# A change to a kernel

A Trainium2 kernel in raw Bass. Each change is traced through the code before it is run; then its result is given, and at the end why.

## The inputs

From the reference program:

~~~python
kernel_name = 'mk_decoder_preln_d1_seqx_r4_ad7e61'
~~~

The reference program's inputs, by name, type and shape:

~~~text
x: float32 [8, 256, 512]
ctx_2048: float32 [8, 256, 512]
L0_attn_Wq: float32 [512, 512]
L0_attn_bq: float32 [512]
L0_attn_Wk: float32 [512, 512]
L0_attn_bk: float32 [512]
L0_attn_Wv: float32 [512, 512]
L0_attn_bv: float32 [512]
L0_attn_Wo: float32 [512, 512]
L0_attn_bo: float32 [512]
L0_xattn_ssm_kernel: float32 [32, 512]
L0_xattn_D: float32 [32]
L0_ffn_Wr: float32 [512, 12]
L0_ffn_br: float32 [12]
L0_ffn_w1: float32 [12, 512, 1280]
L0_ffn_b1: float32 [12, 1280]
L0_ffn_w2: float32 [12, 1280, 512]
L0_ffn_b2: float32 [12, 512]
L0_ffn_Wp1: float32 [512, 256]
L0_ffn_bp1: float32 [256]
L0_ffn_Wp2: float32 [256, 1]
L0_ffn_bp2: float32 [1]
~~~

## The kernel

This version passes the check below. Parts that the changes do not touch are left out, as marked.

~~~python
from contextlib import ExitStack
import concourse.bass as bass
from concourse import mybir
F32 = mybir.dt.float32
F32R = mybir.dt.float32r
I32 = mybir.dt.int32
BF16 = mybir.dt.bfloat16
U32 = mybir.dt.uint32
ACT = mybir.ActivationFunctionType
ALU = mybir.AluOpType
AX_X = mybir.AxisListType.X
P = 128
B, S, D = 8, 256, 512
KD = D // P
TPB = S // P
NT = B * TPB
HEADS = 16
HD = D // HEADS
START, RECENT = 26, 64
NK = START + RECENT
SCALE = float(HD) ** -0.5
EPS = 1e-5
SH = 32
CH = 8
LB = D // P
# ... lines 26 to 34 left out
GROUP = 4
NKV = 4
QE = 2 * CH
KPAD = 640
# ... lines 39 to 44 left out
WS = KD * FF + KF * D
WC = 512
# ... lines 47 to 50 left out
WQ = WS // NPART
# ... lines 52 to 55 left out
C_IOTA = C_ONE + P
C_ROPE = C_IOTA + P
# ... lines 58 to 60 left out
HALVES = 2
BH = B // HALVES
C_GRP = C_TRASH + 1
NCONST = C_GRP + 2 * BH - 1
def view(ap, off, dims):
    return bass.AP(tensor=ap.tensor, offset=ap.offset + off, ap=[ap.ap[0]] + [list(d) for d in dims])
def bc(ap, n):
    return bass.AP(tensor=ap.tensor, offset=ap.offset, ap=[list(d) for d in ap.ap] + [[0, n]])
class Steps:
    def __init__(self, eng, sem, base=0):
        self.eng, self.sem, self.base, self.n = eng, sem, base, 0
    def do(self, ins):
        self.n += 1
        ins.then_inc(self.sem, 1)
        self.eng.wait_ge(self.sem, self.base + self.n)
def attention(nc, xs, cst, x, wqT, wkT, wvT, woT, bq, bk, bv, bo, consts, qe, taps, diag, kpad):
    with ExitStack() as ctx:
        def sb(name, shape, dt=F32):
            return ctx.enter_context(nc.sbuf_tensor(name, shape, dt))
        def psum(name, shape):
# ... lines 81 to 98 stand in the diff
        mx = sb("mx", [P, HEADS])
        nmx = sb("nmx", [P, TPB, HEADS])
        pm = sb("pm", [P, TPB, HEADS * NK])
# ... lines 102 to 108 stand in the diff
        rstd1 = sb("rstd1", [P, TPB])
        power = sb("power", [P, NT])
        turn = sb("turn_a", [P, 1])
        xn1 = sb("xn1", [P, TPB, D])
        dd = sb("dd", [SH, 1])
        kp = pT[0:SH, 0:KPAD]
        bank = psum("bank", [P, 8, 512])
        ps_t = bank[:, 0]
        ps_o = bank[:, 1].rearrange("p (k n) -> p k n", k=KD)
        ps_p = bank[:, 2:4]
        ps_s = bank[:, 4:8]
        X_PARTS = ((0, 1), (1, 2), (2, 4), (4, B))
        x_in = [sem(f"x_in{i}") for i in range(len(X_PARTS))]
        c_in, wq_in, wk_in, wv_in, wo_in, b_in = (sem(n) for n in ("c_in", "wq_in", "wk_in", "wv_in", "wo_in", "b_in"))
# ... lines 123 to 128 stand in the diff
        qkv_done = sem("qkv_done")
        wo_done = sem("wo_done")
        p_evac = sem("p_evac")
        roped = sem("roped")
        s_done = sem("s_done")
# ... lines 134 to 140 left out
        o_evac = sem("o_evac")
        dve_step = sem("dve_step")
        pool_step = sem("pool_step")
# ... lines 144 to 152 left out
        taps_in, pad_zero, pad_ready, pad_out = (sem(n) for n in ("taps_in", "pad_zero", "pad_ready", "pad_out"))
        def t_xt(b, t):
            return (t, 5 + t)[b] if isinstance(b, int) and b < 2 else 7 * b - 4 + t
        def t_qk(b, j):
            if isinstance(b, int) and b < 2:
                return 5 * b + 2 + j
            return 7 * b + (-1, 0, 2)[j]
        def t_nt(b, t):
            if not isinstance(b, int) or b < B - 2:
                return 7 * b + (12, 15)[t]
            return 7 * B - 4 + 2 * (b - B + 2) + t
        def p_qkv(b, j):
            return 4 + 6 * (b - 1) + (0, 1, 2, 4)[j] if not isinstance(b, int) or b else j
# ... lines 166 to 171 stand in the diff
        @block.sync
        def _(sp):
            xt = x.rearrange("b (t p) d -> p (b t) d", p=P)
# ... lines 175 to 194 stand in the diff
        @block.scalar
        def _(act):
            act.dma_start(cst[:], consts).then_inc(c_in, 16)
            act.wait_ge(c_in, 16)
            for t, src in ((bias_q, bq), (bias_k, bk), (bias_v, bv), (bias_o, bo)):
                act.dma_start(t[:], src.partition_broadcast(P)).then_inc(b_in, 16)
            act.sem_inc(pt_evac, 1)
            act.sem_inc(o_evac, 1)
# ... lines 203 to 214 stand in the diff
                evac(qkt_done, 3 * b + 3, kT[:], ps_t[:].rearrange("p (k n) -> p k n", k=KD)[:, :, 0:NK])
            def exps(b, t, halves=(0, 1), at=4):
                for f in halves:
                    act.wait_ge(nmx_ready, 4 * b + 2 * t + f + 1)
                    for s in range(8 * f, 8 * f + 8):
                        last = nc.scalar.activation(pm[:, t, s * NK:(s + 1) * NK],
                                                    bank[:, at + s // 4, (s % 4) * NK:(s % 4 + 1) * NK], ACT.Exp,
# ... lines 222 to 224 left out
            def evac_pt(b, t):
                for f in range(2):
                    act.wait_ge(pt_done, 4 * b + 2 * t + f + 1)
                    nc.scalar.activation(view(pT[:], f * 8 * P, [[4 * P, 2], [1, 4 * P]]),
                                         ps_s[0:NK, 2 * f:2 * f + 2], ACT.Copy).then_inc(pt_evac, 1)
            def evac_n(b):
                act.wait_ge(nt_done, 2 * b + 1)
# ... lines 232 to 238 stand in the diff
                exps(b, 0)
                evac_pt(b, 0)
                if late:
                    evac_n(b - 1)
                evac_o(b, 0)
# ... lines 244 to 246 left out
                if not last:
                    evac_q(b + 1, 1)
                evac_pt(b, 1)
                if not last:
                    evac_k(b + 1)
# ... lines 252 to 261 stand in the diff
            batch(0, False, True, False)
            with act.Fori(1, B - 2) as b:
                batch(b, True, True, False)
            batch(B - 2, True, False, False)
            b = B - 1
# ... lines 267 to 271 left out
            evac_n(b - 1)
            evac_o(b, 1)
            evac_n(b)
        @block.gpsimd
        def _(pool):
# ... lines 277 to 287 stand in the diff
                    return view(a, k, [[HD, HEADS], [2, HD // 2]])
                def full(a):
                    return view(a, 0, [[HD, HEADS], [2, HD // 2], [1, 2]])
                nc.gpsimd.tensor_tensor(pair(rs[0:n], 0), pair(src, 1), sin, ALU.mult)
                nc.gpsimd.tensor_tensor(pair(rs[0:n], 1), pair(src, 0), sin, ALU.mult)
                steps.do(nc.gpsimd.tensor_tensor(full(rc[0:n]), full(src), cos, ALU.mult))
                nc.gpsimd.tensor_tensor(pair(out, 0), pair(rc[0:n], 0), pair(rs[0:n], 0), ALU.subtract)
                nc.gpsimd.tensor_tensor(pair(out, 1), pair(rc[0:n], 1), pair(rs[0:n], 1), ALU.add)\
                    .then_inc(roped, 1)
                pool.wait_ge(roped, roped_index(b, j) + 1)
            def roped_index(b, j):
                return 3 * b + j
            def inverse_std(b):
                pool.wait_ge(var1_ready, b + 1)
                nc.gpsimd.tensor_tensor(rstd1[:], rstd1[:], power[:, 0:TPB], ALU.pow).then_inc(rstd1_ready, 1)
            def batch(b, late, last):
# ... lines 304 to 310 stand in the diff
            nc.gpsimd.memset(power[:], -0.5).then_inc(power_ready, 1)
            pool.wait_ge(power_ready, 1)
            def first_std(n, lo, hi):
                pool.wait_ge(var_ready, n + 1)
                r = rstd[:, lo:hi]
                nc.gpsimd.tensor_tensor(r, r, power[:, lo:hi], ALU.pow).then_inc(std_ready, 1)
# ... lines 317 to 327 stand in the diff
            inverse_std(B - 1)
        @block.vector
        def _(dve):
            steps = Steps(dve, dve_step)
            def stats_of(i):
                dve.wait_ge(x_in[i], 16)
                for n in range(TPB * X_PARTS[i][0], TPB * X_PARTS[i][1]):
                    nc.vector.bn_stats(stats[:, n], xs[:, n]).then_inc(stats_done, 1)
            def variance_of(lo, hi):
                dve.wait_ge(stats_done, hi)
                for n in range(lo, hi):
                    nc.vector.bn_aggr(mv[:, n], stats[:, n]).then_inc(aggr_done, 1)
                dve.wait_ge(aggr_done, hi)
                nc.vector.tensor_scalar(rstd[:, lo:hi], mv[:, lo:hi, 1], EPS, None, ALU.add).then_inc(var_ready, 1)
            def settle():
                nc.vector.tensor_tensor(turn[:], bias_o[:, 0:1], bias_o[:, 0:1], ALU.add)
            def normalise(b, t):
                if not isinstance(b, int) or b:
                    dve.wait_ge(xt_done, 2 * b + t - 1)
                i = 2 * b + t
                nc.vector.tensor_scalar(xn[:, t], xs[:, i], mv[:, i, 0:1], rstd[:, bass.ds(i, 1)],
                                        ALU.subtract, ALU.mult).then_inc(xn_ready, 1)
            def add_bias(b, j, bank):
                dve.wait_ge(qkv_done, 4 * b + j + 1)
# ... lines 352 to 363 stand in the diff
                    sc = view(bank[:], (at + 2 * f) * 512, [[512, 2], [NK, 4], [1, NK]])
                    steps.do(nc.vector.tensor_reduce(view(mx[:], 8 * f, [[4, 2], [1, 4]]), sc, AX_X, ALU.max))
                    nc.vector.tensor_scalar(nmx[:, t, 8 * f:8 * f + 8], mx[:, 8 * f:8 * f + 8], -SCALE, None,
                                            ALU.mult).then_inc(nmx_ready, 1)
            def softmax_sum(b, t, steps, halves=(0, 1)):
                for f in halves:
                    dve.wait_ge(exp_done, 4 * b + 2 * t + f + 1)
                    probs = view(half(pm, t, f), 0, [[NK, 8], [1, NK]])
                    d, rd = den[:, t, 8 * f:8 * f + 8], rden[:, t, 8 * f:8 * f + 8]
                    steps.do(nc.vector.reciprocal(rd, d))
                    nc.vector.tensor_tensor(probs, probs, bc(rd, NK), ALU.mult).then_inc(p_ready, 1)
            def residual(b, t, last, steps):
                dve.wait_ge(wo_done, 2 * b + t + 1)
                i = 2 * b + t
                bank = (bank_wo_last if last else bank_wo)[t]
                ins = nc.vector.tensor_tensor(yo[:], ps_p[:, bank], bias_o[:], ALU.add)
                ins.then_inc(p_evac, 1)
                dve.wait_ge(p_evac, p_wo(b, t, last) + 1)
                steps.do(nc.vector.tensor_tensor(xs[:, i], xs[:, i], yo[:], ALU.add))
                settle()
                nc.vector.bn_stats(stats1[:, t], xs[:, i]).then_inc(stats1_done, 1)
            def variance(b):
                dve.wait_ge(stats1_done, TPB * b + TPB)
                settle()
                for t in range(TPB):
                    nc.vector.bn_aggr(mv1[:, t], stats1[:, t]).then_inc(aggr1_done, 1)
                dve.wait_ge(aggr1_done, TPB * b + TPB)
                nc.vector.tensor_scalar(rstd1[:], mv1[:, :, 1], EPS, None, ALU.add).then_inc(var1_ready, 1)
            def normalise_1(b):
                dve.wait_ge(rstd1_ready, b + 1)
                if not isinstance(b, int) or b:
                    dve.wait_ge(nt_done, TPB * b)
                for t in range(TPB):
                    nc.vector.tensor_scalar(xn1[:, t], xs[:, TPB * b + t], mv1[:, t, 0:1], rstd1[:, t:t + 1],
                                            ALU.subtract, ALU.mult).then_inc(xn1_ready, 1)
            def evac_n(b):
                dve.wait_ge(nt_done, TPB * b + TPB)
# ... lines 401 to 406 stand in the diff
                if late:
                    variance(b - 1)
                softmax_sum(b, 0, steps)
                if not last:
                    add_bias(b + 1, 0, bank_qkv[0])
                    add_bias(b + 1, 1, bank_qkv[1])
                if late:
                    normalise_1(b - 1)
# ... lines 415 to 451 stand in the diff
            assert loop.n == per_batch, loop.n
            tail = Steps(dve, dve_step, base=steps.n + per_batch * (B - 2))
            batch(B - 2, True, False, False, tail)
            def take_pt(f):
                dve.wait_ge(pt_done, 4 * B - 1 + f)
                if f == 0:
                    dve.wait_ge(pv_done, 2 * B - 1)
                nc.vector.tensor_copy(view(pT[:], f * 8 * P, [[4 * P, 2], [1, 4 * P]]), ps_s[0:NK, 2 * f:2 * f + 2])\
                    .then_inc(pt_evac_last, 1)
            b = B - 1
            softmax_top(b, 0, tail)
            softmax_top(b, 1, tail, 0)
            variance(b - 1)
            softmax_sum(b, 0, tail)
# ... lines 466 to 475 stand in the diff
            evac_n(B - 1)
        @block.tensor
        def _(pe):
            pe.wait_ge(c_in, 16)
            ident = cst[:, C_ID:C_ID + P]
            def free_t(idx):
                if not isinstance(idx, int) or idx:
                    pe.wait_ge(t_evac, idx)
            def free_p(idx):
                if not isinstance(idx, int) or idx > 1:
                    pe.wait_ge(p_evac, idx - 1)
            def transposes(idx, done, src, rows):
                free_t(idx)
                for k in range(KD):
                    last = nc.tensor.transpose(ps_t[:, k * P:k * P + rows], src[0:rows, k * P:(k + 1) * P],
                                               ident[0:rows, 0:rows])
                last.then_inc(done, 1)
            def x_t(b, t):
                pe.wait_ge(xn_ready, 2 * b + t + 1)
# ... lines 495 to 522 stand in the diff
                if free is None:
                    pe.wait_ge(pt_evac, 4 * b + 2 * t + 1)
                else:
                    free()
                for k in range(KD):
                    for g in range(4):
                        last = nc.tensor.matmul(bank[:, at + g, k * NK:(k + 1) * NK],
                                                qT[g * HD:(g + 1) * HD, t, k], kT[g * HD:(g + 1) * HD, k],
                                                start=True, stop=True)
                last.then_inc(s_done, 1)
            def p_t(b, t, f):
                pe.wait_ge(p_ready, 4 * b + 2 * t + f + 1)
                for h in range(8 * f, 8 * f + 8):
                    last = nc.tensor.transpose(ps_s[0:NK, h // 4, (h % 4) * P:(h % 4 + 1) * P],
                                               pm[:, t, h * NK:(h + 1) * NK], ident)
                last.then_inc(pt_done, 1)
            def p_v(b, t, last=False):
# ... lines 540 to 543 left out
                if t == 0:
                    pe.wait_ge(p_evac, 4 + 6 * b)
                pe.wait_ge(o_evac, 2 * b + t + 1)
                for k in range(KD):
                    for g in range(4):
                        head, at = 4 * k + g, (4 * g + k) * P
                        last = nc.tensor.matmul(ps_o[g * HD:(g + 1) * HD, k], vv[:, head * HD:(head + 1) * HD],
                                                pT[:, at:at + P], start=True, stop=True)
# ... lines 552 to 557 stand in the diff
                    project(b + 1, 1, bank_qkv[1])
                p_t(b, 0, 0)
                p_t(b, 0, 1)
                if not last:
                    project(b + 1, 2, bank_qkv[2])
                if late:
# ... lines 564 to 566 left out
                if not last:
                    qk_t(b + 1, 0)
                w_o(b, 0, last)
                if not last:
                    qk_t(b + 1, 1)
# ... lines 572 to 576 left out
                p_t(b, 1, 1)
                if not last:
                    qk_t(b + 1, 2)
                p_v(b, 1)
                if x_next:
                    x_t(b + 2, 0)
# ... lines 583 to 599 stand in the diff
            batch(B - 2, True, False, False)
            def four_banks_free():
                pe.wait_ge(t_evac, t_qk(B - 1, 2) + 1)
                pe.wait_ge(p_evac, p_wo(B - 2, 1, False) + 1)
                pe.wait_ge(o_evac, 2 * B - 1)
# ... lines 605 to 623 left out
def convolution(nc, xs, cst, qe, res, ctx_rev, kpad, prob, wr, br, b1, b1_sb, x2d, xnd, acc):
    with ExitStack() as ctx:
        def sb(name, shape, dt=F32):
            return ctx.enter_context(nc.sbuf_tensor(name, shape, dt))
        def sem(name):
            return ctx.enter_context(nc.semaphore(name))
# ... lines 630 to 644 left out
        xT = sb("xT_c", [P, B, KD * P])
# ... lines 646 to 648 left out
        ps = ctx.enter_context(nc.psum_tensor("ps_b", [P, 8, 512], F32))
# ... lines 650 to 731 left out
        def _(pool):
            def multiply(h):
# ... lines 734 to 744 left out
                nc.gpsimd.tensor_tensor(
                    view(kv[:, buf], 0, [[NPAIR, LB * B], [ND - 1, CH], [1, ND - 1]]),
                    view(c, 0, [[CE, LB * B], [1, CH], [0, ND - 1]]),
                    view(c, 0, [[CE, LB * B], [1, CH], [1, ND - 1]]), ALU.mult).then_inc(kv_ready, 1)
            def inverse_std(n):
                pool.wait_ge(aggr, n + 1)
                r = rstd[:, n:n + 1]
                nc.gpsimd.tensor_scalar(r, mv[:, n, 1:2], EPS, None, ALU.add).then_inc(scaled, 1)
# ... lines 753 to 756 left out
                nc.gpsimd.tensor_tensor(m, mv[:, n, 0:1], r, ALU.mult).then_inc(scaled, 1)
                pool.wait_ge(scaled, 2 * n + 2)
                nc.gpsimd.tensor_scalar(m, m, -1.0, None, ALU.mult).then_inc(nmr_ready, 1)
# ... lines 760 to 775 left out
        def _(act):
# ... lines 777 to 812 left out
            def evac_sums(n):
# ... lines 814 to 818 left out
                nc.scalar.activation(split_row(added[:]), gap_view(0), ACT.Copy).then_inc(added_ready, 1)
            def evac_lt(g):
# ... lines 821 to 823 left out
                nc.scalar.activation(lT[:], lt[:, 0:P], ACT.Copy).then_inc(lt_evac, 1)
# ... lines 825 to 854 left out
        def _(pe):
# ... lines 856 to 877 left out
            def sum_t(n):
# ... lines 879 to 883 left out
                for l in range(LB):
                    at = (l * B + b) * S + t * P
                    last = nc.tensor.transpose(sums_slot(n, l), res[:, at:at + P], ident)
                last.then_inc(rt_done, 1)
            def x_t(n):
                pe.wait_ge(xn_ready, n + 1)
                free_banks(HALF + 7 + 2 * n if n < IN_TURNED else SH)
                if n > IN_TURNED + 1:
                    pe.wait_ge(xt_evac, n - 1)
                for k in range(KD):
                    last = nc.tensor.transpose(turned_slot(n, k), xn[:, n % 2, k * P:(k + 1) * P], ident)
                last.then_inc(xt_done, 1)
# ... lines 896 to 943 left out
        def _(dve):
            v = nc.vector
            def contract(h):
# ... lines 947 to 961 left out
                v.tensor_reduce(view(res[:], h * CH, [[S, LB * B], [1, CH]]),
                                view(o, 0, [lb_o, [CH, CH], [1, CH]]), AX_X, ALU.add).then_inc(res_ready, 1)
                dve.wait_ge(res_ready, h + 1)
            def add_conv(n):
                x2 = xs[:, token_tile(n)]
                if n < IN_SUMS:
                    dve.wait_ge(added_ready, n + 1)
                    v.tensor_tensor(x2, x2, added[:], ALU.add).then_inc(x2_ready, 1)
                else:
                    dve.wait_ge(rt_done, n + 1)
                    v.tensor_tensor(x2, x2, ps[:, n % 2], ALU.add).then_inc(x2_ready, 1)
# ... lines 973 to 976 left out
            def take_logits(g):
                dve.wait_ge(logit_done, g + 1)
                first = token_tile(GROUP * g)
                v.tensor_tensor(view(prob[:], first * E, [[TPB * E, GROUP], [1, E]]),
                                view(lg, 0, [[HD, GROUP], [1, E]]),
                                view(br_sb[:], 0, [[0, GROUP], [1, E]]), ALU.add).then_inc(logit_read, 1)
# ... lines 983 to 1002 left out
def route(nc, cst, prob, w_hi, w_lo, split_done, wcat, b2, b2_sb, b2_in, b2_ready, xnd, first, tabs):
    gidx, sidx, wt, eid, tstart_i, wexp = tabs
    gi, xg, gi_ready, g_in = first
    with ExitStack() as ctx:
        def sb(name, shape, dt=F32):
            return ctx.enter_context(nc.sbuf_tensor(name, shape, dt))
        def psum(name, shape):
            return ctx.enter_context(nc.psum_tensor(name, shape, F32))
        def sem(name):
            return ctx.enter_context(nc.semaphore(name))
# ... lines 1013 to 1029 left out
        PLACE, TILE = NT * P, NT * COLS
# ... lines 1031 to 1047 left out
        def value_hot(k):
            at = 2 * PLACE + (k % 2) * 2 * TILE
# ... lines 1050 to 1061 left out
        def _(act):
# ... lines 1063 to 1065 left out
            def upper(q):
                act.wait_ge(w_in[q], 16)
                nc.scalar.activation(w_hi[:, 0, q * WQ:(q + 1) * WQ], w_lo[:, 0, q * WQ:(q + 1) * WQ].bitcast(F32),
                                     ACT.Copy).then_inc(cast, 1)
            nc.scalar.activation(up_h[:], cst[:, C_UP:C_UP + P], ACT.Copy).then_inc(ones_ready, 1)
            nc.scalar.activation(one_h[:], cst[:, C_ONE:C_ONE + P], ACT.Copy).then_inc(ones_ready, 1)
# ... lines 1072 to 1110 left out
        def _(dve):
            v = nc.vector
            steps = Steps(dve, dve_step)
            do = steps.do
            def lower(q):
                dve.wait_ge(cast, q + 1)
                raw = w_lo[:, 0, q * WQ:(q + 1) * WQ]
# ... lines 1118 to 1121 left out
            v.tensor_tensor(ex[:], prob[:], bc(mx, E), ALU.subtract).then_inc(exp_in, 1)
# ... lines 1123 to 1137 left out
            v.tensor_tensor(ex[:], prob[:], bc(den, E), ALU.subtract).then_inc(exp_in, 1)
            do(v.tensor_scalar(sel[:], rank[:], float(TOPK), None, ALU.is_lt))
            v.tensor_reduce(total[:, 0], sel[:].rearrange("p t e -> p e t"), AX_X, ALU.add).then_inc(sel_ready, 1)
# ... lines 1141 to 1145 left out
            v.tensor_reduce(total[:, 1], ew[:].rearrange("p t e -> p e t"), AX_X, ALU.add).then_inc(ew_ready, 1)
# ... lines 1147 to 1150 left out
            full = view(work[:], 0, [[NT, E], [1, NT]])
# ... lines 1152 to 1154 left out
            pair = view(work[:], 0, [[E, E], [1, E]])
# ... lines 1156 to 1181 left out
            for k in range(TOPK):
# ... lines 1183 to 1193 left out
                v.tensor_tensor(oa[:, :, 1], in_tile, bc(iota_h[:, 0:NT], COLS), ALU.mult).then_inc(hot_ready, 1)
# ... lines 1195 to 1220 left out
            v.tensor_scalar(b2_sb[:, 0], b2_sb[:, 0], wexp[:, 0:1], None, ALU.mult).then_inc(b2_ready, 1)
def experts(nc, cst, w_hi, w_lo, stage, stage_in, split_done, wcat, b2, b2_sb, b2_in, b2_ready, b1_sb, xnd, x2d, x2,
# ... lines 1223 to 1226 left out
    with ExitStack() as ctx:
        def sb(name, shape, dt=F32):
            return ctx.enter_context(nc.sbuf_tensor(name, shape, dt))
        def psum(name, shape):
            return ctx.enter_context(nc.psum_tensor(name, shape, F32))
        def sem(name):
            return ctx.enter_context(nc.semaphore(name))
# ... lines 1234 to 1238 left out
        xh = sb("xh", [P, KD * P], F32R)
        xl = sb("xl", [P, KD * P], F32R)
# ... lines 1241 to 1246 left out
        ps_t = psum("ps_td", [P, 3, 512])
# ... lines 1248 to 1251 left out
        xh_ready = sem("xh_ready")
# ... lines 1253 to 1264 left out
        w_rounded = sem("w_rounded")
# ... lines 1266 to 1269 left out
        def _(sp):
            def load(e, slot):
                n = first_tile(sp, e - 1, 1)
                row = sp.snap(e * D) if not isinstance(e, int) else e * D
                for c in range(NCHUNK):
                    at = sp.snap(e * (P * WS) + c * WC)
# ... lines 1276 to 1289 left out
            for h in range(HALVES):
                part = slice(h * NT // HALVES, (h + 1) * NT // HALVES)
                sp.dma_start(x2[:, part], x2t[:, part]).then_inc(x2_in, 16)
            for dst, src in end_small:
                sp.dma_start(dst, src).then_inc(small_in, 16)
            sp.wait_ge(added, 16 * NTILE)
            sums = acc.rearrange("(t p) d -> p t d", p=P)
            for b in range(B):
                sp.dma_start(o[:, TPB * b:TPB * (b + 1)], sums[:, TPB * b:TPB * (b + 1)]).then_inc(o_in[b], 16)
        @block.vector
        def _(dve):
            def split(e, c):
                n = e * NCHUNK + c
                at = (e % 2) * WS + c * WC
                hi, lo = (view(w[:], at, [[1, WC]]) for w in (w_hi, w_lo))
                dve.wait_ge(stage_in[c % NSTAGE], (e - 1) * (16 * NCHUNK // NSTAGE) + 16 * (c // NSTAGE) + 16)
                nc.vector.tensor_copy(hi, stage[:, c % NSTAGE]).then_inc(w_rounded, 1)
                dve.wait_ge(w_rounded, n - NCHUNK + 1)
                nc.vector.tensor_tensor(lo, stage[:, c % NSTAGE], hi.bitcast(F32), ALU.subtract).then_inc(split_done, 1)
            dve.wait_ge(xl_ready, 2)
            for q in range(NPART // 2, NPART):
                raw = w_lo[:, 0, q * WQ:(q + 1) * WQ]
                nc.vector.tensor_tensor(raw, raw.bitcast(F32), w_hi[:, 0, q * WQ:(q + 1) * WQ].bitcast(F32),
                                        ALU.subtract).then_inc(split_done, PER)
            with dve.Fori(1, E) as e:
# ... lines 1315 to 1324 left out
                nc.vector.tensor_tensor(b2_w, b2_w, view(wexp[:], e, [[0, D]]), ALU.mult).then_inc(b2_ready, 1)
# ... lines 1326 to 1332 left out
        def _(pool):
# ... lines 1334 to 1345 left out
            def x_lo(i):
                pool.wait_ge(xh_ready, i + 2)
                nc.gpsimd.tensor_tensor(xl[:], xf[:], xh[:].bitcast(F32), ALU.subtract).then_inc(xl_ready, 1)
            def h_lo(i):
                pool.wait_ge(hh_ready, i + 1)
                nc.gpsimd.tensor_tensor(hl[:], h[:], hh[:].bitcast(F32), ALU.subtract).then_inc(hl_ready, 1)
            def result(i, par, later):
# ... lines 1353 to 1371 left out
                pool.indirect_dma_start(acc, bass.IndirectOffsetOnAxis(ap=si[:, par:par + 1], axis=0),
                                        y[:, par], None, compute_op=ALU.add).then_inc(added, 16)
# ... lines 1374 to 1394 left out
        def _(act):
            act.sem_inc(xh_ready, 1)
            act.sem_inc(relu_done, 1)
            act.sem_inc(y_evac, 1)
            def evac_x(i):
# ... lines 1400 to 1402 left out
                nc.scalar.activation(xh[:], ps_x[:], ACT.Copy).then_inc(xh_ready, 1)
            def evac_h(i):
                act.wait_ge(hl_ready, i + 1)
                for c, (lo, hi) in enumerate(CHUNKS):
                    act.wait_ge(h_done, 3 * i + c + 2)
                    nc.scalar.activation(h[:, lo:hi], ps_h[:, c, 0:hi - lo], ACT.Copy).then_inc(h_evac, 1)
            def hidden(i):
                e = act.value_load(eid[0:1, bass.ds(i, 1)], min_val=0, max_val=E - 1)
                nc.scalar.activation(b1_now[:], b1_sb[:, bass.ds(e * KF, KF)], ACT.Copy).then_inc(b1_ready, 1)
# ... lines 1412 to 1418 left out
                nc.scalar.activation(hh[:], h[:], ACT.Copy).then_inc(hh_ready, 1)
            def evac_y(i, par, later):
# ... lines 1421 to 1423 left out
                nc.scalar.activation(y[:, par], ps_y[:], ACT.Copy, scale=wt[:, bass.ds(i, 1)]).then_inc(y_evac, 1)
# ... lines 1425 to 1442 left out
        def _(pe):
# ... lines 1444 to 1448 left out
            def x_t(i, j, par):
                pe.wait_ge(g_in[par], 16 * j + 16)
                pe.wait_ge(xh_ready, i + 1)
                for k in range(KD):
                    last = nc.tensor.transpose(ps_x[:, k * P:(k + 1) * P], xg[:, par, k * P:(k + 1) * P], ident)
                last.then_inc(x_done, 1)
            def part(w, e, at, n):
                return view(w[:], (e % 2) * WS + at, [[1, n]])
            def first_product(i, e, first):
                pe.wait_ge(split_done, e * NCHUNK + N1)
                pe.wait_ge(xh_ready, i + 2)
# ... lines 1460 to 1508 left out
def finish(nc, cst, x2, x2_in, end, gate, out):
# ... lines 1510 to 1512 left out
    with ExitStack() as ctx:
        def sb(name, shape, dt=F32):
            return ctx.enter_context(nc.sbuf_tensor(name, shape, dt))
        def psum(name):
            return ctx.enter_context(nc.psum_tensor(name, [P, HALVES, 512], F32))
        def sem(name):
            return ctx.enter_context(nc.semaphore(name))
        g = sb("g_sb", [P, NT, D])
        pair = view(g[:], 0, [[TPB * D, B], [1, D]])
# ... lines 1522 to 1535 left out
        def _(sp):
            dst = out.rearrange("b (t p) d -> p (b t) d", p=P)
            for b in range(B):
                sp.wait_ge(gated, TPB * (b + 1))
                sp.dma_start(dst[:, TPB * b:TPB * (b + 1)], g[:, TPB * b:TPB * (b + 1)]).then_inc(stored, 16)
            sp.wait_ge(stored, 16 * B)
        @block.scalar
        def _(act):
            for h in range(HALVES):
# ... lines 1545 to 1547 left out
                nc.scalar.activation(pooled[:], ps_pool[0:BH, h], ACT.Copy, scale=1.0 / S).then_inc(pooled_ready, 1)
# ... lines 1549 to 1560 left out
        def _(pe):
            ident = cst[0:BH, C_ID:C_ID + BH]
            def pool_half(h):
                for b in range(h * BH, (h + 1) * BH):
                    pe.wait_ge(paired, b + 1)
                    at = C_GRP + BH - 1 - b % BH
# ... lines 1567 to 1618 left out
def decoder_layer(nc, out, **a):
    with ExitStack() as ctx:
        def sb(stack, name, shape, dt=F32):
            return stack.enter_context(nc.sbuf_tensor(name, shape, dt))
        cst = sb(ctx, "cst", [P, NCONST])
# ... lines 1624 to 1630 left out
        with ExitStack() as mid:
            prob = sb(mid, "prob", [P, NT, E])
            with ExitStack() as early:
                xs = sb(early, "xs", [P, NT, D])
                qe = sb(early, "qe", [P, LB * B * SH * CH])
# ... lines 1636 to 1641 left out
            with ExitStack() as late:
                w_hi = late.enter_context(nc.sbuf_tensor("w_hi", [P, 2, WS], F32R, side="right"))
                w_lo = late.enter_context(nc.sbuf_tensor("w_lo", [P, 2, WS], F32R, side="right"))
# ... lines 1645 to 1655 left out
                end = (o, [late.enter_context(nc.semaphore(f"o_in{b}")) for b in range(B)], end_small,
                       late.enter_context(nc.semaphore("small_in_e")))
                with ExitStack() as busy:
                    def right(name, shape, dt=F32):
                        return busy.enter_context(nc.sbuf_tensor(name, shape, dt, side="right"))
# ... lines 1661 to 1666 left out
                    first = (right("gi", [P, 2], U32), right("xg", [P, 2, D]), busy.enter_context(nc.semaphore("gi_ready")),
                             [busy.enter_context(nc.semaphore(f"g_in{i}")) for i in range(2)])
# ... lines 1669 to 1719 left out
~~~

## The check

Each version is built for the chip and then run in the instruction-level simulator with its race detector on. The run must end, and the outputs must be finite and agree with the reference within bounds. A version can fail by a data race, a semaphore race, a deadlock, NaN or inf, wrong values, a read of memory that it has not written, or a refusal by the build. The simulator fills memory that was never written with NaN and refuses most reads of bytes that still belong to an earlier tile.

## Change 1, to the kernel above

~~~diff
--- before.py
+++ after.py
@@ -81,18 +81,20 @@
             return ctx.enter_context(nc.psum_tensor(name, shape, F32))
         def sem(name):
             return ctx.enter_context(nc.semaphore(name))
-        wq, wk, wv, wo = (sb(n, [P, KD * D]) for n in ("wq", "wk", "wv", "wo"))
+        whi = [sb(n, [P, KD * D], F32R) for n in ("wq_hi", "wk_hi", "wv_hi", "wo_hi")]
+        wlo = [sb(n, [P, KD * D], F32R) for n in ("wq_lo", "wk_lo", "wv_lo", "wo_lo")]
+        raw = [qe[:, j * KD * D:(j + 1) * KD * D] for j in range(4)]
+        WQ_, WK_, WV_, WO_ = range(4)
         bias_q, bias_k, bias_v, bias_o = (sb(n, [P, D]) for n in ("bias_q", "bias_k", "bias_v", "bias_o"))
         stats = sb("stats", [P, NT, 6])
         mv = sb("mv", [P, NT, 2])
         rstd = sb("rstd", [P, NT])
         xn = sb("xn", [P, TPB, D])
-        xT = sb("xT", [P, TPB, KD, P])
-        xkT = sb("xkT", [P, KD, NK])
+        xh, xl = (sb(n, [P, TPB, KD, P], F32R) for n in ("xT_hi", "xT_lo"))
+        xkh, xkl = (sb(n, [P, KD, NK], F32R) for n in ("xkT_hi", "xkT_lo"))
         qkb = sb("qkb", [P, 3, D])
         rc = sb("rc", [P, D])
         rs = sb("rs", [P, D])
-        qkr = sb("qkr", [P, 3, D])
         qT = sb("qT", [P, TPB, KD, P])
         kT = sb("kT", [P, KD, NK])
         vv = sb("vv", [NK, D])
@@ -102,7 +104,7 @@
         den = sb("den", [P, TPB, HEADS])
         rden = sb("rden", [P, TPB, HEADS])
         pT = sb("pT", [NK, HEADS * P])
-        oT = sb("oT", [P, KD, P])
+        oh, ol = (sb(n, [P, KD, P], F32R) for n in ("oT_hi", "oT_lo"))
         yo = sb("yo", [P, D])
         stats1 = sb("stats1", [P, TPB, 6])
         mv1 = sb("mv1", [P, TPB, 2])
@@ -123,6 +125,8 @@
         var_ready = sem("var_ready")
         std_ready = sem("std_ready")
         xn_ready = sem("xn_ready")
+        w_rounded, w_split = sem("w_rounded_a"), sem("w_split")
+        xh_ready, oh_ready = sem("xh_ready_a"), sem("oh_ready")
         xt_done = sem("xt_done")
         qkt_done = sem("qkt_done")
         t_evac = sem("t_evac")
@@ -166,6 +170,8 @@
         def p_wo(b, t, last):
             return 4 + 6 * b + (t if last else (3, 5)[t])
         bank_qkv0, bank_qkv, bank_wo, bank_wo_last = (0, 1, 0, 1), (0, 1, 0, 0), (1, 1), (0, 1)
+        def key_part(t):
+            return ((0, START, 0), (P - RECENT, P, START))[t]
         def half(buf, t, f):
             return buf[:, t, f * 8 * NK:(f + 1) * 8 * NK]
         block = ctx.enter_context(nc.Block())
@@ -175,20 +181,20 @@
             def load_x(i):
                 part = slice(TPB * X_PARTS[i][0], TPB * X_PARTS[i][1])
                 sp.dma_start(xs[:, part, :], xt[:, part, :]).then_inc(x_in[i], 16)
-            def load_w(w, src, done):
-                sp.dma_start(w[:].rearrange("p (k n) -> p k n", k=KD),
+            def load_w(j, src, done):
+                sp.dma_start(raw[j].rearrange("p (k n) -> p k n", k=KD),
                              src.rearrange("(k p) n -> p k n", p=P)).then_inc(done, 16)
             load_x(0)
-            load_w(wq, wqT, wq_in)
-            load_x(1)
-            load_w(wk, wkT, wk_in)
-            load_w(wv, wvT, wv_in)
-            load_x(2)
-            load_w(wo, woT, wo_in)
-            load_x(3)
+            load_w(WQ_, wqT, wq_in)
             sp.dma_start(dd[:], diag.rearrange("(h a) -> h a", a=1)).then_inc(taps_in, 16)
             sp.wait_ge(pad_zero, 1)
             sp.dma_start(kp[:, P - 1:P - 1 + D], taps).then_inc(taps_in, 16)
+            load_x(1)
+            load_w(WK_, wkT, wk_in)
+            load_w(WV_, wvT, wv_in)
+            load_w(WO_, woT, wo_in)
+            load_x(2)
+            load_x(3)
             sp.wait_ge(pad_ready, 1)
             sp.dma_start(kpad, kp).then_inc(pad_out, 16)
             sp.wait_ge(pad_out, 16)
@@ -203,12 +209,18 @@
             def evac(done, n, dst, src):
                 act.wait_ge(done, n)
                 nc.scalar.activation(dst, src, ACT.Copy).then_inc(t_evac, 1)
+            def round_w(j):
+                act.wait_ge((wq_in, wk_in, wv_in, wo_in)[j], 16)
+                for f in range(2):
+                    part = slice(f * KD * D // 2, (f + 1) * KD * D // 2)
+                    nc.scalar.activation(whi[j][:, part], raw[j][:, part], ACT.Copy)\
+                        .then_inc(w_rounded, 1)
             def evac_x(b, t):
-                lo, hi, at = ((0, START, 0), (P - RECENT, P, START))[t]
+                lo, hi, at = key_part(t)
                 act.wait_ge(xt_done, 2 * b + t + 1)
                 ps = ps_t[:].rearrange("p (k n) -> p k n", k=KD)
-                nc.scalar.activation(xkT[:, :, at:at + hi - lo], ps[:, :, lo:hi], ACT.Copy)
-                nc.scalar.activation(xT[:, t], ps, ACT.Copy).then_inc(t_evac, 1)
+                nc.scalar.activation(xkh[:, :, at:at + hi - lo], ps[:, :, lo:hi], ACT.Copy)
+                nc.scalar.activation(xh[:, t], ps, ACT.Copy).then_inc(xh_ready, 1)
             def evac_q(b, t):
                 evac(qkt_done, 3 * b + t + 1, qT[:, t].rearrange("p k n -> p (k n)"), ps_t[:])
             def evac_k(b):
@@ -232,7 +244,7 @@
                 nc.scalar.activation(q_tile(qe, b, 0), ps_tile(ps_t), ACT.Copy).then_inc(t_evac, 1)
             def evac_o(b, t):
                 act.wait_ge(pv_done, 2 * b + t + 1)
-                nc.scalar.activation(oT[:], ps_o[:], ACT.Copy).then_inc(o_evac, 1)
+                nc.scalar.activation(oh[:], ps_o[:], ACT.Copy).then_inc(oh_ready, 1)
             def batch(b, late, x_next, last):
                 if not last:
                     evac_x(b + 1, 1)
@@ -252,10 +264,14 @@
                 evac_o(b, 1)
                 if x_next:
                     evac_x(b + 2, 0)
+            round_w(WQ_)
             evac_x(0, 0)
             evac_x(0, 1)
+            round_w(WK_)
             evac_q(0, 0)
+            round_w(WV_)
             evac_q(0, 1)
+            round_w(WO_)
             evac_k(0)
             evac_x(1, 0)
             act.wait_ge(pad_out, 16)
@@ -277,11 +293,9 @@
             def rope(b, j, steps):
                 idx = p_qkv(b, j)
                 pool.wait_ge(p_evac, idx + 1)
-                if not isinstance(b, int) or b:
-                    pool.wait_ge(qkt_done, 3 * b + j - 2)
                 n = P if j < 2 else NK
                 src = qkb[0:n, j]
-                out = qkr[0:n, j]
+                out = qkb[0:n, j]
                 cos = view(cst[0:n], C_ROPE + j * HD, [[0, HEADS], [1, HD // 2], [0, 2]])
                 sin = view(cst[0:n], C_ROPE + j * HD + HD // 2, [[0, HEADS], [1, HD // 2]])
                 def pair(a, k):
@@ -304,7 +318,7 @@
                 if late:
                     inverse_std(b - 1)
                 if not last:
-                    steps = Steps(pool, pool_step, base=3 * b + 3)
+                    steps = Steps(pool, pool_step, base=3 * b)
                     for j in range(3):
                         rope(b + 1, j, steps)
             nc.gpsimd.memset(kp, 0.0).then_inc(pad_zero, 1)
@@ -317,11 +331,9 @@
             first_std(0, 0, TPB)
             first_std(1, TPB, 2 * TPB)
             pool.wait_ge(c_in, 16)
-            first = Steps(pool, pool_step)
-            for j in range(3):
-                rope(0, j, first)
-            first_std(2, 2 * TPB, NT)
+            first_std(2, 2 * TPB, 4 * TPB)
             batch(0, False, False)
+            first_std(3, 4 * TPB, NT)
             with pool.Fori(1, B - 1) as b:
                 batch(b, True, False)
             batch(B - 1, True, True)
@@ -352,12 +364,44 @@
                 n = P if j < 2 else NK
                 if not isinstance(b, int) or b:
                     if j < 3:
-                        dve.wait_ge(roped, 3 * b + j - 2)
+                        dve.wait_ge(qkt_done, 3 * b + j - 2)
                     else:
                         dve.wait_ge(pv_done, 2 * b)
                 dst = vv[:] if j == 3 else qkb[0:n, j]
                 bias = (bias_q, bias_q, bias_k, bias_v)[j]
                 nc.vector.tensor_tensor(dst, ps_p[0:n, bank], bias[0:n], ALU.add).then_inc(p_evac, 1)
+            def split_w(j):
+                for f in range(2):
+                    part = slice(f * KD * D // 2, (f + 1) * KD * D // 2)
+                    dve.wait_ge(w_rounded, 2 * j + f + 1)
+                    nc.vector.tensor_tensor(wlo[j][:, part], raw[j][:, part], whi[j][:, part].bitcast(F32),
+                                            ALU.subtract).then_inc(w_split, 1)
+            def low_x(b, t):
+                lo, hi, at = key_part(t)
+                dve.wait_ge(xh_ready, 2 * b + t + 1)
+                ps = ps_t[:].rearrange("p (k n) -> p k n", k=KD)
+                nc.vector.tensor_tensor(xkl[:, :, at:at + hi - lo], ps[:, :, lo:hi],
+                                        xkh[:, :, at:at + hi - lo].bitcast(F32), ALU.subtract)
+                nc.vector.tensor_tensor(xl[:, t], ps, xh[:, t].bitcast(F32), ALU.subtract).then_inc(t_evac, 1)
+            def low_o(b, t):
+                dve.wait_ge(oh_ready, 2 * b + t + 1)
+                nc.vector.tensor_tensor(ol[:], ps_o[:], oh[:].bitcast(F32), ALU.subtract).then_inc(o_evac, 1)
+            def rope_first(j):
+                dve.wait_ge(p_evac, j + 1)
+                n = P if j < 2 else NK
+                src, half_ = qkb[0:n, j], HD // 2
+                cos = view(cst[0:n], C_ROPE + j * HD, [[0, HEADS], [1, half_], [0, 2]])
+                sin = view(cst[0:n], C_ROPE + j * HD + half_, [[0, HEADS], [1, half_]])
+                def pair(a, k):
+                    return view(a, k, [[HD, HEADS], [2, half_]])
+                def full(a):
+                    return view(a, 0, [[HD, HEADS], [2, half_], [1, 2]])
+                nc.vector.tensor_tensor(pair(rs[0:n], 0), pair(src, 1), sin, ALU.mult)
+                nc.vector.tensor_tensor(pair(rs[0:n], 1), pair(src, 0), sin, ALU.mult)
+                steps.do(nc.vector.tensor_tensor(full(rc[0:n]), full(src), cos, ALU.mult))
+                nc.vector.tensor_tensor(pair(src, 0), pair(rc[0:n], 0), pair(rs[0:n], 0), ALU.subtract)
+                nc.vector.tensor_tensor(pair(src, 1), pair(rc[0:n], 1), pair(rs[0:n], 1), ALU.add).then_inc(roped, 1)
+                dve.wait_ge(roped, j + 1)
             def softmax_top(b, t, steps, at=4):
                 dve.wait_ge(s_done, 2 * b + t + 1)
                 for f in range(2):
@@ -401,6 +445,15 @@
                 nc.vector.tensor_copy(q_tile(qe, b, 1), ps_tile(ps_t)).then_inc(t_evac, 1)
             def batch(b, late, x_next, last, steps):
                 softmax_top(b, 0, steps)
+                if isinstance(b, int) and b == 0:
+                    low_x(1, 0)
+                if not last:
+                    low_x(b + 1, 1)
+                if isinstance(b, int) and b == 0:
+                    split_w(WO_)
+                    stats_of(2)
+                    variance_of(2 * TPB, 4 * TPB)
+                    dve.wait_ge(std_ready, 3)
                 if x_next:
                     normalise(b + 2, 0)
                     normalise(b + 2, 1)
@@ -415,37 +468,49 @@
                 if not last:
                     add_bias(b + 1, 2, bank_qkv[2])
                 softmax_top(b, 1, steps)
+                low_o(b, 0)
                 softmax_sum(b, 1, steps)
                 residual(b, 0, last, steps)
                 if late:
                     evac_n(b - 1)
                 if not last:
                     add_bias(b + 1, 3, bank_qkv[3])
+                low_o(b, 1)
+                if x_next:
+                    low_x(b + 2, 0)
                 residual(b, 1, last, steps)
             stats_of(0)
             variance_of(0, TPB)
             dve.wait_ge(std_ready, 1)
             normalise(0, 0)
             normalise(0, 1)
+            split_w(WQ_)
+            low_x(0, 0)
+            low_x(0, 1)
+            dve.wait_ge(taps_in, 32)
+            nc.vector.tensor_tensor(kp[:, P - 1:P], kp[:, P - 1:P], dd[:], ALU.add).then_inc(pad_ready, 1)
             stats_of(1)
             variance_of(TPB, 2 * TPB)
+            dve.wait_ge(c_in, 16)
+            dve.wait_ge(b_in, 64)
+            add_bias(0, 0, bank_qkv0[0])
+            rope_first(0)
+            split_w(WK_)
+            add_bias(0, 1, bank_qkv0[1])
+            rope_first(1)
+            split_w(WV_)
+            add_bias(0, 2, bank_qkv0[2])
+            rope_first(2)
             dve.wait_ge(std_ready, 2)
             normalise(1, 0)
             normalise(1, 1)
-            dve.wait_ge(b_in, 64)
-            add_bias(0, 0, bank_qkv0[0])
-            add_bias(0, 1, bank_qkv0[1])
-            stats_of(2)
-            add_bias(0, 2, bank_qkv0[2])
-            stats_of(3)
-            variance_of(2 * TPB, NT)
             add_bias(0, 3, bank_qkv0[3])
-            dve.wait_ge(std_ready, 3)
-            dve.wait_ge(taps_in, 32)
-            nc.vector.tensor_tensor(kp[:, P - 1:P], kp[:, P - 1:P], dd[:], ALU.add).then_inc(pad_ready, 1)
             per_batch = 10
             head = Steps(dve, dve_step, base=steps.n)
             batch(0, False, True, False, head)
+            stats_of(3)
+            variance_of(4 * TPB, NT)
+            dve.wait_ge(std_ready, 4)
             with dve.Fori(1, B - 2) as b:
                 loop = Steps(dve, dve_step, base=steps.n + per_batch * b)
                 batch(b, True, True, False, loop)
@@ -466,10 +531,12 @@
             softmax_sum(b, 1, tail, (0,))
             normalise_1(b - 1)
             take_pt(0)
+            low_o(b, 0)
             softmax_sum(b, 1, tail, (1,))
             take_pt(1)
             residual(b, 0, True, tail)
             evac_n(b - 1)
+            low_o(b, 1)
             residual(b, 1, True, tail)
             variance(B - 1)
             normalise_1(B - 1)
@@ -495,28 +562,36 @@
                 transposes(t_xt(b, t), xt_done, xn[:, t], P)
             def qk_t(b, j):
                 pe.wait_ge(roped, 3 * b + j + 1)
-                transposes(t_qk(b, j), qkt_done, qkr[:, j], P if j < 2 else NK)
+                transposes(t_qk(b, j), qkt_done, qkb[:, j], P if j < 2 else NK)
             def n_t(b, t):
                 pe.wait_ge(xn1_ready, 2 * b + t + 1)
                 transposes(t_nt(b, t), nt_done, xn1[:, t], P)
+            def three_terms(out, hi, lo, j, first, lo_wait):
+                for k in range(KD):
+                    if first and k % 2 == 0:
+                        pe.wait_ge(w_split, 2 * j + k // 2 + 1)
+                    part = slice(k * D, (k + 1) * D)
+                    nc.tensor.matmul(out, hi[k], whi[j][:, part], start=(k == 0), stop=False)
+                    nc.tensor.matmul(out, hi[k], wlo[j][:, part], start=False, stop=False)
+                lo_wait()
+                for k in range(KD):
+                    last = nc.tensor.matmul(out, lo[k], whi[j][:, k * D:(k + 1) * D], start=False, stop=(k == KD - 1))
+                return last
             def project(b, j, bank):
                 free_p(p_qkv(b, j))
-                pe.wait_ge(t_evac, t_xt(b, 1 if j else 0) + 1)
-                w = (wq, wq, wk, wv)[j]
+                t = 1 if j else 0
+                pe.wait_ge(xh_ready, 2 * b + t + 1)
                 n = P if j < 2 else NK
-                for k in range(KD):
-                    lhs = xT[:, j, k] if j < 2 else xkT[:, k]
-                    last = nc.tensor.matmul(ps_p[0:n, bank], lhs, w[:, k * D:(k + 1) * D],
-                                            start=(k == 0), stop=(k == KD - 1))
-                last.then_inc(qkv_done, 1)
+                hi, lo = ([a[:, j, k] if j < 2 else c[:, k] for k in range(KD)] for a, c in ((xh, xkh), (xl, xkl)))
+                three_terms(ps_p[0:n, bank], hi, lo, (WQ_, WQ_, WK_, WV_)[j], isinstance(b, int) and b == 0,
+                            lambda: pe.wait_ge(t_evac, t_xt(b, t) + 1)).then_inc(qkv_done, 1)
             def w_o(b, t, last):
-                idx = p_wo(b, t, last)
-                free_p(idx)
-                pe.wait_ge(o_evac, 2 * b + t + 2)
-                for k in range(KD):
-                    mm = nc.tensor.matmul(ps_p[:, (bank_wo_last if last else bank_wo)[t]], oT[:, k],
-                                          wo[:, k * D:(k + 1) * D], start=(k == 0), stop=(k == KD - 1))
-                mm.then_inc(wo_done, 1)
+                free_p(p_wo(b, t, last))
+                pe.wait_ge(oh_ready, 2 * b + t + 1)
+                hi, lo = ([a[:, k] for k in range(KD)] for a in (oh, ol))
+                three_terms(ps_p[:, (bank_wo_last if last else bank_wo)[t]], hi, lo, WO_,
+                            isinstance(b, int) and b == 0,
+                            lambda: pe.wait_ge(o_evac, 2 * b + t + 2)).then_inc(wo_done, 1)
             def scores(b, t, free=None, at=4):
                 if t == 0:
                     pe.wait_ge(t_evac, t_qk(b, 2) + 1)
@@ -552,6 +627,8 @@
                 last.then_inc(pv_done, 1)
             def batch(b, late, x_next, last):
                 scores(b, 0)
+                if isinstance(b, int) and b == 0:
+                    x_t(1, 0)
                 if not last:
                     x_t(b + 1, 1)
                     project(b + 1, 0, bank_qkv[0])
@@ -583,17 +660,13 @@
                 w_o(b, 1, last)
             x_t(0, 0)
             x_t(0, 1)
-            pe.wait_ge(wq_in, 16)
             project(0, 0, bank_qkv0[0])
             project(0, 1, bank_qkv0[1])
-            pe.wait_ge(wk_in, 16)
             project(0, 2, bank_qkv0[2])
-            pe.wait_ge(wv_in, 16)
+            qk_t(0, 0)
             project(0, 3, bank_qkv0[3])
-            for j in range(3):
-                qk_t(0, j)
-            pe.wait_ge(wo_in, 16)
-            x_t(1, 0)
+            qk_t(0, 1)
+            qk_t(0, 2)
             batch(0, False, True, False)
             with pe.Fori(1, B - 2) as b:
                 batch(b, True, True, False)
~~~

### Trace

1. The hunks in order.
- Buffers: wq..wo go; whi and wlo (8 tensors, F32R, [P, 2048]) come; raw weights land in qe. xT, xkT and oT become hi/lo pairs; qkr goes.
- Semaphores: w_rounded, w_split, xh_ready, oh_ready are new.
- SP: weights load into raw[j]; the taps load moves ahead of load_x(1).
- ACT: round_w is new; evac_x and evac_o write hi and increment xh_ready/oh_ready instead of t_evac/o_evac.
- Pool: rope is in place in qkb; batch-0 rope leaves; the Steps base becomes 3*b; first_std has four parts.
- DVE: split_w, low_x, low_o, rope_first; prologue reordered.
- PE: three_terms; x_t(1,0) moves into batch 0.

2. Space. Removed per partition: 4*8 KiB weights, xT 4 KiB, xkT 4*90*4=1440 B, qkr 6 KiB, oT 2 KiB. Added: 64 KiB weights, xh/xl 8 KiB, xk 2880 B, oh/ol 4 KiB. Net is 32768+4096+1440+2048-6144 = 34208 B. Other totals involve sizes at left-out lines (NCONST, the tensors of decoder_layer). In attention: new weights 65536, biases 8192, xn 4096, xh/xl 8192, xk 2880, qkb 6144, rc+rs 4096, qT 4096, kT 1440, vv 2048, pm 2*16*90*4=11520, pT 8192, o pair 4096, yo 2048, xn1 4096, small about 1.5 KiB: about 138 KB. xs is 32768; qe is LB*B*SH*CH = 4*8*32*8 = 8192 floats = 32768. Sum about 204 KB = 199 KiB, plus cst: ident, one, iota, up, rope columns, about 3 to 4 KB. The limit is near 208 KiB (212992 B). 203.7 KB plus 4 KB is near 208 KB in decimal, under about 208 KiB but close, so bytes are needed.

3. Bytes: 65536+8192=73728; stats 16*6*4=384, mv 128, rstd 64: 74304; xn 4096: 78400; xh/xl 8192: 86592; xk 2880: 89472; qkb 6144: 95616; rc, rs 4096: 99712; qT 4096: 103808; kT 1440: 105248; vv 2048: 107296; mx 64, nmx 128, pm 11520: 119008; den, rden 256: 119264; pT 8192: 127456; oh/ol 4096: 131552; yo 2048: 133600; stats1 48, mv1 16, rstd1 8, power 64, turn 4, dd 4: 133744; xn1 4096: 137840. With xs and qe: 203376. cst: identity 512, one 512, iota 512, probably up 512, rope 3*HD*4=384, group and small columns: about 2.5 to 3.5 KB. prob is 16*E*4, E unseen but small. The total is about 207 KB against about 208 KiB, leaving several KB. Padding and left-out allocations decide the rest; the printed lines show a fit.

4. Does raw in qe collide with other writers of qe? raw[3] covers columns 6144 to 8191, ending exactly at 8192. The writers of qe are `q_tile(qe, b, 0)` on ACT and q_tile on DVE in evac_n(b), first run with b=0 inside batch 1. Readers of raw are round_w on ACT and split_w on DVE. ACT's evac_n(0) waits nt_done >= 1; PE's n_t waits xn1_ready, which DVE increments in normalise_1(0) after split_w(WO_) in its stream. Is split_w completed by then? PE's w_o(0,0) waits w_split 7 and 8 through `first`, and DVE waits wo_done in residual before variance(0). That chain covers all raw reads. round_w precedes split by w_rounded. Closed.

5. w_split counts: WQ 2, WK 4, WV 6, WO 8. `2*j + k//2 + 1` gives 1,2 for j=0 and 7,8 for WO. All increments come from DVE in order. project(0,1) has j=1 but weight WQ_, correctly passed. w_rounded likewise.

6. F32R operands: activation writes F32R, and tensor_tensor writes F32R wlo, xl, ol; both matmul operands are F32R. The subtraction reads hi through bitcast(F32). The later passing code does `xl` the same way. In low_x a PSUM operand and one SBUF operand are within VectorE's limit of one PSUM tensor input.

7. PSUM accumulation: each group opens with start=True at k=0 and continues; final stop at lo k=KD-1. Banks 2 and 3 hold project and w_o alternately through free_p. Groups never interleave on PE, since three_terms runs whole.

8. Bank 0 (ps_t): ACT reads it in evac_x, then DVE in low_x after xh_ready, then t_evac. xkh is written by an activation without increment just before xh; ACT completes in FIFO order, and xh_ready comes after it. The same holds for DVE's xkl. PE transposes wait t_evac = idx, so ps_t is not overwritten early. t_evac is now incremented by ACT and DVE; each idx waits for all earlier, so order is forced.

9. t index order. t_xt(0,0)=0,(0,1)=1; qk_t(0,j)=2,3,4; t_xt(1,0)=5, (1,1)=6; qk_t(1,·)=7,8,9. PE: x_t, x_t, qk_t(0,0), (0,1), (0,2), x_t(1,0) after scores(0,0), x_t(1,1). Consistent. ACT: evac_q, q, k, evac_x(1,0), matching.

10. xh reuse: evac_x(b+1,0) overwrites xh[:,0] and xkh while projections of b may read them. evac_x(1,0) waits xt_done 3, which PE posts after project(0,3) in order, and matmuls complete in order. For b+2: x_t(b+2,0) follows project(b+1,3), whose place is at left-out line 572 to 576 presumably; DVE's add_bias(b+1,3) precedes low_x(b+2,0) in order. xl is written by DVE after xt_done in the same way.

11. oh/ol reuse: evac_o(b,1) waits pv_done, after w_o(b,0) in PE order. o_evac: initial ACT sem_inc 1, then low_o. p_v waits 2b+t+1, w_o lo 2b+t+2. A race between the ACT sem_inc and DVE increments: p_v(0,0) waits 1, and low_o(0,0) needs pv_done 1, so ordered.

12. DVE/PE deadlock in batch 0. DVE: softmax_top(0,0), low_x(1,0), low_x(1,1), split WO, stats. PE: scores(0,0), x_t(1,0), x_t(1,1) (free_t 6 needs low_x(1,0)), project(1,0). Good. ACT: evac_x(1,0), pad wait, evac_x(1,1). pad_out needs pad_ready from DVE's prologue, which needs taps_in 32, needing pad_zero; fine. kp is pT rows, first written by evac_pt(0,0) after pad_out. SP's load_x(2) is issued before the pad_ready wait, so no cycle.
low_o(0) in the loop: after softmax_top(b,1), DVE waits oh_ready 2b+1. ACT's evac_o(b,0) follows evac_pt(b,0), which needs p_t, from softmax_sum(b,0), earlier on DVE. scores(b,1) needs pt_evac, which precedes w_o. ACT's evac_n(b-1) before evac_o(b,0) needs nt_done from normalise_1(b-1), before low_o in DVE. Good. PE's w_o(b,0) lo waits low_o(b,0); DVE reaches it after softmax_top(b,1), which needs s_done from scores(b,1). The order of scores(b,1) against w_o(b,0) lies at left-out lines, 564 to 566 or 572 to 576.

13. Test that order by p_v(b,0) and qk_t. PE prints: p_t, project 2, [564-566], qk_t(b+1,0), w_o(b,0), qk_t(b+1,1), [572-576], p_t(b,1,1). If scores(b,1) sits before w_o (564-566 must hold n_t, scores, p_v in three lines: the n_t call under `if late`, then `scores(b, 1)` and `p_v(b, 0)`), no cycle. The line count supports it.

14. Last batch: DVE does softmax_top(b,1,tail,0) early, take_pt(0), then low_o(b,0). take_pt(0) waits pv_done 2B-1, so low_o's oh_ready follows. softmax_sum half 1 then take_pt(1). PE's w_o(B-1,0) may precede p_t(·,1,1) safely, since low_o does not need it.

15. Rope in place. DVE's add_bias waits qkt_done 3b+j-2, so the old transposes have read qkb. Pool rope reads src into rs and rc; the write to out starts after steps.do waits on the rc write, which is third: do the rs writes finish? Both rs instructions precede it and each Q7 core treats its own 16 partitions in order. Batch 0 on DVE uses rc and rs; Pool's rope(1,0) waits p_evac 5, posted by add_bias(0,3) and later, after rope_first(2) waited roped 3. The index p_qkv(1,0)=4 needs p_evac >= 5, add_bias(1,0). Ordered. DVE's `dve.wait_ge(roped, j+1)` orders its writes. Pool Steps: base=3*b with b+1 roped: batch 0 base 0, three do's, so base 3 for b=1. Correct. roped continues at 3.

16. dve_step: steps.n now counts three rope_first do's before head; head base = steps.n = 3, and `steps.n + per_batch*b` carries it. per_batch stays 10: low_x/low_o use no do. softmax_top gives 2+2, softmax_sum 2+2, residual 1+1: ten. Good.

17. x statistics. normalise(2,·) in batch 0 needs std 3 = tiles 4..7 = x part 2 (batches 2,3); x part 3 is batches 4 to 7, stats after batch 0, std 4. Pool: first_std(2) precedes batch(0); it waits var_ready 3, from DVE in batch 0 before add_bias(1,0); no cycle. first_std(3) runs after rope for batch 1; DVE waits std 4 after batch 0. aggr_done and stats_done thresholds: stats_done hi=8 after parts 0-2. mv for batch 2, 3 is ordered by the aggr_done wait. normalise(2,0) waits xt_done 3, normalise(2,1) waits 4; PE has both issued without them. Good.

18. rope_first's DVE quadrants: all inputs start at partition 0. The SBUF starts in step 6 likewise. The cst read follows `dve.wait_ge(c_in, 16)`.

19. Weighing: no fault stands. The riskiest access is the raw weights in qe against evac_n(0), closed by the w_split waits in w_o(0,0) and the wo_done wait in residual. The three-term product keeps nearly fp32 accuracy, dropping only lo*lo. Left-out space and PE lines remain the doubt; a pass is expected.

Verdict before the run: it passes the check (chance of passing: 77 in 100).

### Result

The version passed the check. It also gave the right result on a Trainium2 chip.

## Why change 1 passed

A near version deadlocked:

~~~text
DeadlockException: Deadlock detected!
simulate(): machine quiescent with 43 timeline(s) still parked — deadlock:
  core 0 I-105: parked on SemWait { wait: SyncWait { sync_type: semaphore, id: 117, ant_name: Some("xt_done"), wait_mode: sem_ge_imm, wait_value: Some(4), wait_reg: None }, receive_overhead_ns: 8 }
  core 0 I-1188: parked on SemWait { wait: SyncWait { sync_type: semaphore, id: 119, ant_name: Some("t_evac"), wait_mode: sem_ge_imm, wait_value: Some(6), wait_reg: None }, receive_overhead_ns: 29 }
[cut]
~~~

From that version to this one:

~~~diff
--- before.py
+++ after.py
@@ -447,8 +447,9 @@
                 softmax_top(b, 0, steps)
                 if isinstance(b, int) and b == 0:
-                    split_w(WO_)
+                    low_x(1, 0)
                 if not last:
                     low_x(b + 1, 1)
                 if isinstance(b, int) and b == 0:
+                    split_w(WO_)
                     stats_of(2)
                     variance_of(2 * TPB, 4 * TPB)
~~~

The weakest place is bank 0, `ps_t`, at the first trip. `evac_x` no longer increments `t_evac`; it posts `xh_ready`, and for an x tile only DVE's `low_x` posts `t_evac`. So each `x_t` needs one `low_x`. In steady state `low_x(b + 2, 0)` at a batch's end serves the next batch. Tile (1, 0) has no earlier batch: `low_x(0, 0)` and `low_x(0, 1)` stand in the prologue, and `low_x(1, 0)` stands in batch 0 under `b == 0`.

The near version lacks that line altogether. Its `t_evac` stops at 5: two from `low_x`, three from `evac_q`, `evac_q`, `evac_k`. PE's `x_t(1, 1)` has index `t_xt(1, 1)` = 6, so `free_t` waits for 6, which is likely I-1188. ACT's `evac_x(1, 1)` waits `xt_done` 4, likely I-105, and DVE's `low_x(1, 1)` then waits `xh_ready` 4. None can move.

In the passing version `low_x(1, 0)` waits only for `xh_ready` 3, which ACT posts in its own prologue once `x_t(1, 0)` runs at the start of PE's batch 0. It supplies the sixth increment. The near version also had `split_w(WO_)` earlier; by the code that placement makes no cycle, but this was not run alone. The rule comes from the code: a wait for n needs increments that add up to n, posted without it.

The trace in hindsight. Step 12 decided it, with "free_t 6 needs low_x(1,0)"; step 9 had the index 6. Step 19 ranked the raw weights in `qe` as riskiest; the near run points to `t_evac` instead, though step 4's chain does hold.

False words: step 15, "p_evac 5, posted by add_bias(0,3)": that call posts the fourth increment, and `add_bias(1, 0)` the fifth, as the same step later says. Step 12, kp "first written by evac_pt(0,0)": Pool's `memset(kp, 0.0)` and the taps load write it before.

Steps 2, 3, 10, 13 and 14 rested partly on left-out lines or a guess; the pass settles that the kernel fits and finishes, not each guessed line.

To carry over. When an evacuation is split over two engines and the bank's release moves to the second, count the releases for each transpose from the first trip, including tiles that the steady loop handles one batch ahead.
